# A change to a kernel

A Trainium2 kernel in raw Bass. Each change is traced through the code before it is run; then its result is given, and at the end why.

## The inputs

The reference program's inputs, by name, type and shape:

~~~text
x: float32 [16, 128, 256]
cond_2048: float32 [16, 256]
L0_cond_Wq: float32 [128, 128]
L0_cond_Wo: float32 [128, 128]
L1_cond_ada_w: float32 [256, 1536]
L1_cond_ada_b: float32 [1536]
L1_cond_qkv_w: float32 [256, 6144]
L1_cond_qkv_b: float32 [6144]
L1_cond_out_w: float32 [2048, 256]
L1_cond_out_b: float32 [256]
L1_cond_ffn_w1: float32 [256, 1024]
L1_cond_ffn_b1: float32 [1024]
L1_cond_ffn_w2: float32 [1024, 256]
L1_cond_ffn_b2: float32 [256]
~~~

## The kernel

This version passes the check below. Parts that the changes do not touch are left out, as marked.

~~~python
from contextlib import ExitStack
import concourse.bass as bass
from concourse import mybir
ALU = mybir.AluOpType
ACT = mybir.ActivationFunctionType
F32 = mybir.dt.float32
F32R = mybir.dt.float32r
I32 = mybir.dt.int32
AX_X = mybir.AxisListType.X
P = 128
B, T, DIM = 16, 128, 256
NH, DK = 8, 16
UNITS = B // 2 * 4
NEG = -1e30
H, DH = 16, 128
KT = DIM // P
# ... lines 17 to 19 left out
GB = 4
NG = B // GB
GT = GB * T
# ... lines 23 to 28 left out
SC = DH ** -0.5
# ... lines 30 to 33 left out
C_AQ, C_AK, C_BH, C_RA, C_RB, C_CA, C_CB, C_ID = 0, 1, 2, 3, 4, 5, 6, 8
def wait(eng, sem, value):
    if not isinstance(value, int) or value > 0:
        eng.wait_ge(sem, value)
def build(nc, x, cond, Wq, Wo, ada_w, ada_b, qkv_w, qkv_b, out_w, out_b, ffn_w1, ffn_b1, ffn_w2, ffn_b2, consts, out):
# ... lines 39 to 41 left out
    def sb(ctx, name, shape, dt=F32):
        return ctx.enter_context(nc.sbuf_tensor(name, shape, dt))
    with top:
# ... lines 45 to 58 left out
        psum = [top.enter_context(nc.psum_tensor(f"bank{i}", [P, 512], F32)) for i in range(4)]
# ... lines 60 to 65 left out
        kept = nc.dram_tensor("kept", (B, T, DIM), F32).ap()
        saved, act_x2, dve_x2 = (sem(n) for n in ("saved", "act_x2", "dve_x2"))
        norm2 = Norm(sem, sb, top, "two")
        x2f = sb(top, "x2f", [P, KT, B * T])
# ... lines 70 to 86 left out
        last = nc.scalar.activation(junk(b), X[:, bass.ds(g * GB + b, 1), :].rearrange("p o d -> p (o d)"), ACT.Identity,
                                    accum_out=norm.sums[:, b:b + 1])
# ... lines 89 to 96 left out
        last = nc.scalar.activation(junk(b), X[:, bass.ds(g * GB + b, 1), :].rearrange("p o d -> p (o d)"), ACT.Square,
                                    bias=norm.mean[:, b:b + 1], accum_out=norm.squares[:, b:b + 1])
# ... lines 99 to 117 left out
        last = dve.tensor_scalar(xn[:, b, :], X[:, bass.ds(g * GB + b, 1), :].rearrange("p o d -> p (o d)"),
                                 norm.mean[:, b:b + 1], norm.rst[:, b:b + 1], ALU.add, ALU.mult)
    return last
def first_block(nc, sem, sb, x, cond, Wq, Wo, ada_w, ada_b, qkv_w, qkv_b, out_w, out_b, ffn_b1, ffn_b2,
# ... lines 122 to 124 left out
    with ExitStack() as ctx:
# ... lines 126 to 161 left out
        NGR = UNITS // 4
        def run(eng, step):
            for n in range(-5, 4):
                step(n // 4, n % 4)
            with eng.Fori(1, NGR - 2) as g:
# ... lines 167 to 170 left out
        def unit(g, t, ahead):
            u = g * 4 + t + ahead
            if isinstance(u, int) and not 0 <= u < UNITS:
                return None, None
            return u, (t + ahead) % 4
        def pair(g):
            return not isinstance(g, int) or 0 <= g < NGR
        with nc.Block() as block:
            @block.sync
            def _(sp):
# ... lines 181 to 199 left out
                for dst, src, n in ((adab, ada_b, 12), (ob, out_b, KT), (b1, ffn_b1, MC), (b2, ffn_b2, KT)):
                    sp.dma_start(dst[:, :], src.rearrange("(n p) -> p n", p=P),
# ... lines 202 to 204 left out
                for c in range(W_COLS // CHUNK):
# ... lines 206 to 209 left out
                    if c < QKV_COLS // CHUNK:
                        k, n = divmod(c, 3 * INNER // CHUNK)
                        src = qkv_v[:, k, n * CHUNK:(n + 1) * CHUNK]
                        dst = stage[:, c % 2, :]
                    else:
                        n = c - QKV_COLS // CHUNK
                        src = outw_v[:, n * 4:n * 4 + 4, :]
                        dst = stage[:, c % 2, :].rearrange("p (h n) -> p h n", h=4)
                    if c % 2 == 0 and c // 2 + 1 < NGR:
                        mask(c // 2 + 1)
                    sp.dma_start(dst, src).then_inc(l_st[c % 2], 16)
                    if c % 2 == 1 and c // 2 + 1 < NGR:
                        statics(c // 2 + 1)
            @block.gpsimd
            def _(pool):
# ... lines 225 to 228 left out
                def step(g, t):
                    u, j = unit(g, t, 4)
                    if u is not None:
# ... lines 232 to 238 left out
                    if n is not None:
# ... lines 240 to 245 left out
            def _(pe):
# ... lines 247 to 302 left out
                def step(g, t):
# ... lines 304 to 307 left out
                    if isinstance(g, int) and g == -1 and t >= 2:
                        modulations(t - 2)
                    if u1 is not None:
# ... lines 311 to 321 left out
                    if u2 is not None:
                        wait(pe, pool_st, u2 + 1)
                        scores(u2, j2, 0)
                    if n is not None:
                        if t == 0:
                            wait(pe, act_v, g + 1)
                            wait(pe, act_o, 2 * g)
                            if isinstance(g, int) and g == 0:
# ... lines 330 to 332 left out
                    if u1 is not None:
                        wait(pe, dve_q2, u1 + 1)
                        shifted(u1, j1, 0)
                    if t < 2 and pair(g - 1):
                        wait(pe, act_o, 2 * g + t - 1)
                        if u1 is None:
                            wait(pe, *((dve_x, g - 1), (dve_ctx, 2 * g - 1))[t])
                        for half in range(2):
                            for qt in range(2):
                                last = nc.tensor.transpose(tbank[:, (2 * qt + half) * P:(2 * qt + half + 1) * P],
                                                           oT[:, t, (2 * half + qt) * P:(2 * half + qt + 1) * P], ident)
                        last.then_inc(pe_oT, 1)
                    if t == 2 and pair(g - 1):
                        wait(pe, dve_ctx, 2 * g)
                        for i in range(4):
                            last = nc.tensor.transpose(tbank[:, i * P:(i + 1) * P], ctxs[:, i, :], ident)
                        last.then_inc(pe_ctxT, 1)
                    if t == 3 and pair(g - 1):
                        wait(pe, act_ctxT, g)
                        nc.tensor.matmul(tbank[:, :], wqoT[:, 1, :], ctxT[:, :], start=True,
                                         stop=True).then_inc(pe_out, 1)
                    if u2 is not None:
                        scores(u2, j2, 1)
                    if t == 3 and pair(g + 1):
                        if pair(g - 1):
                            wait(pe, dve_x, g)
                        values(g + 1)
                    if u1 is not None:
                        shifted(u1, j1, 1)
                    if u5 is not None:
                        wait(pe, dve_st, u5)
                        if isinstance(u5, int) and u5 == 4:
                            pe.wait_ge(l_x, 16)
                        nc.tensor.matmul(vbank[:, :].rearrange("p (b d) -> p b d", b=2), wst[:, j5, :],
                                         X[:, bass.ds((g + (t + 5) // 4) * 2, 2), :], start=True,
                                         stop=True).then_inc(pe_proj, 1)
                run(pe, step)
            @block.scalar
            def _(act):
                act.wait_ge(l_cst, 16)
                nc.scalar.copy(identr[:, :], ident).then_inc(act_ident, 1)
                def sums(g, b):
                    wait(act, pe_pv, 4 * g + 4)
                    nc.scalar.copy(oT[:, b, :], O[b][:, :]).then_inc(act_o, 1)
                def step(g, t):
                    n, _ = unit(g, t, 0)
                    u, _ = unit(g, t, 1)
                    u4, _ = unit(g, t, 4)
                    if u4 is not None:
                        wait(act, pe_proj, u4 + 1)
                        nc.scalar.activation(hs[:, :], vbank[:, :], ACT.Identity,
                                             bias=cst[:, C_BH:C_BH + 1]).then_inc(act_h, 1)
                    if t == 0 and pair(g + 1):
                        wait(act, pool_st, 4 * g + 4)
                        wait(act, l_mb, 16 * (g + 2))
                        nc.scalar.activation(R[:, :], mb[:, :], ACT.Identity, bias=cst[:, C_RB:C_RB + 1],
                                             scale=cst[:, C_RA:C_RA + 1])
                        nc.scalar.activation(C[:, :], mb[:, :], ACT.Identity, bias=cst[:, C_CB:C_CB + 1],
                                             scale=cst[:, C_CA:C_CA + 1]).then_inc(act_rc, 1)
                    def exponentials(b):
                        wait(act, pe_st, 2 * u + b + 1)
                        if isinstance(u, int) and u == 0 and b == 0:
                            act.wait_ge(pe_ada, 2)
                        wait(act, pe_pv, u)
                        nc.scalar.activation(pt[:, b, :], ring[:, 2:4, :], ACT.Exp,
                                             scale=DK ** -0.5).then_inc(act_exp, 1)
                    if u is not None:
                        exponentials(0)
                    if t == 2 and pair(g - 1):
                        wait(act, pe_ctxT, g)
                        nc.scalar.copy(ctxT[:, :], tbank[:, :]).then_inc(act_ctxT, 1)
                    if t == 3 and pair(g):
                        sums(g, 0)
                    if n is not None:
                        wait(act, l_st[t // 2], 16 * (g + 1))
                        nc.scalar.copy(w_hi[:, bass.ds(n * 512, 512)],
                                       stage[:, t // 2, t % 2 * 512:t % 2 * 512 + 512]).then_inc(act_hi, 1)
                    if t == 3 and pair(g + 1):
                        wait(act, pe_v, g + 2)
                        if isinstance(g, int) and g == -1:
                            act.wait_ge(pool_set, 1)
                        nc.scalar.copy(V[:, :, :, 0:DK],
# ... lines 415 to 428 stand in the diff
                count = [0]
                def chain(ins):
                    count[0] += 1
                    ins.then_inc(set_done, 1)
                    dve.wait_ge(set_done, count[0])
                dve.wait_ge(pe_wT, 1)
                chain(dve.tensor_copy(wqoT[:, :, :], tbank[:, 0:256].rearrange("p (i n) -> p i n", i=2)))
                dve.tensor_copy(cndT[:, :, :], tbank[:, 256:256 + KT * B].rearrange("p (k n) -> p k n", k=KT)
                                ).then_inc(wT_done, 1)
                dve.wait_ge(pool_set, 1)
                wv = wst[:, :, :].rearrange("p j (s e d) -> p (j s) e d", s=2, d=DK)
                for slot in range(3):
                    last = dve.tensor_copy(wv[:, :, slot, :], wqoT[:, 0, :].rearrange("p (h d) -> p h d", h=NH))
                last.then_inc(wst_done, 1)
                def modulated():
                    dve.wait_ge(pe_ada, 2)
                    dve.wait_ge(l_small, 80)
                    chain(dve.tensor_tensor(ada[:, :, :], O[1][:, 0:12 * B].rearrange("p (m b) -> p m b", m=12),
                                            adab[:, :, None].to_broadcast([P, 12, B]), ALU.add))
                    chain(dve.tensor_scalar(ada[:, 2:4, :], ada[:, 2:4, :], 1.0, None, ALU.add))
                    chain(dve.tensor_scalar(ada[:, 8:10, :], ada[:, 8:10, :], 1.0, None, ALU.add))
                    chain(dve.tensor_tensor(gb1[:, :, :], ada[:, 4:6, :], ob[:, :, None].to_broadcast([P, KT, B]), ALU.mult))
                    chain(dve.tensor_tensor(gb2[:, :, :], ada[:, 10:12, :], b2[:, :, None].to_broadcast([P, KT, B]),
                                            ALU.mult))
                    dve.tensor_scalar(qb_s[:, :], qkvb[:, 0, :], SC, None, ALU.mult).then_inc(ada_done, 1)
                def step(g, t):
                    u, ju = unit(g, t, 1)
                    if u is not None:
                        wait(dve, pe_t, u + 1)
                        dve.tensor_tensor(qst2[:, :], tbank[:, :], qst[:, ju, :].bitcast(F32),
                                          ALU.add).then_inc(dve_q2, 1)
                    u2, _ = unit(g, t, 2)
                    def maxima(b):
                        wait(dve, pe_s, 2 * u2 + b + 1)
                        dst = mcol[:, 2 * b:2 * b + 2, :].rearrange("p q (s r) -> p s q r", s=2)[
                            :, :, :, ROWS_ONE + 1]
                        src = ring[:, 0:2, :].rearrange("p s (q k) -> p s q k", q=2)
                        dve.tensor_reduce(dst, src, AX_X, ALU.max, negate=True).then_inc(dve_max, 1)
                    if u2 is not None:
                        maxima(0)
                    u, ju = unit(g, t, 4)
                    if u is not None:
                        wait(dve, act_h, u + 1)
                        h = hs[:, :].bitcast(F32)
                        dve.scalar_tensor_tensor(qst[:, ju, :], h, cst[:, C_AQ:C_AQ + 1], vbank[:, :],
                                                 ALU.mult, ALU.add)
                        dve.scalar_tensor_tensor(kst[:, ju, :], h, cst[:, C_AK:C_AK + 1], vbank[:, :],
                                                 ALU.mult, ALU.add).then_inc(dve_st, 1)
                    if t < 2 and pair(g - 1):
                        wait(dve, pe_oT, 2 * g + t - 1)
                        ov = tbank[:, :].rearrange("p (h d) -> p h d", d=HP)
                        dve.reciprocal(rin[:, t, :], ov[:, :, DK]).then_inc(dve_rin, 1)
                        wait(dve, dve_rin, 2 * g + t - 1)
                        ctx_v = ctxs[:, 2 * t:2 * t + 2, :].rearrange("p q (f a n) -> p (q f) a n", f=2, a=2)
                        ov_v = ov.rearrange("p (x a e) d -> p x a e d", a=2, e=2)
                        rin_v = rin[:, t, :].rearrange("p (x a e) -> p x a e", a=2, e=2)
                        for a in range(2):
                            last = dve.tensor_tensor(ctx_v[:, :, (a + t) % 2, :].rearrange("p x (e d) -> p x e d", e=2),
                                                     ov_v[:, :, a, :, 0:DK],
                                                     rin_v[:, :, a, :, None].to_broadcast([P, 4, 2, DK]), ALU.mult)
                        last.then_inc(dve_ctx, 1)
                    if t == 3 and pair(g - 1):
                        wait(dve, pe_out, g)
                        xg = X[:, bass.ds(g * 2 - 2, 2), :]
                        dve.tensor_tensor(xg, tbank[:, :].rearrange("p (b d) -> p b d", b=2), xg,
                                          ALU.add).then_inc(dve_x, 1)
                    if u2 is not None:
                        maxima(1)
                    if isinstance(g, int) and g == -1 and t == 3:
# ... lines 498 to 504 stand in the diff
    terms = [(w, x, k) for k in ks for w, x in ((w_hi, x_hi), (w_hi, x_lo), (w_lo, x_hi))]
    for i, (w, x, k) in enumerate(terms):
        last = nc.tensor.matmul(bank, w(k), x(k), start=(start and i == 0), stop=(stop and i == len(terms) - 1))
    return last
def attention(nc, sem, sb, kept, saved, norm1, norm2, X, w_hi, w_lo, ada, gb1, qkvb, qb_s, ident,
              banks, ffn_w1, ffn_w2, x2f, act_x2, dve_x2):
    UN = NG * H
    Qb, Kb, Vb, Sb, Tb, Ob = banks[0:6]
    Yb = banks[6:8]
    with ExitStack() as ctx:
        x1f = sb(ctx, "x1f", [P, KT, GT])
        x1h = sb(ctx, "x1h", [P, KT, GT], F32R)
        x1l = sb(ctx, "x1l", [P, KT, GT], F32R)
        Q = sb(ctx, "Q", [P, 2, GT])
        K = sb(ctx, "K", [P, 2, GT])
        V = sb(ctx, "Vv", [P, 2, GB, 2 * DH])
        probs = sb(ctx, "probs", [P, 2, GB, T])
        pT = sb(ctx, "pT", [P, GT])
        oh = sb(ctx, "oh", [P, GT], F32R)
        ol = sb(ctx, "ol", [P, GT], F32R)
        yg = sb(ctx, "yg", [P, KT, GT])
        raw = sb(ctx, "raw", [P, 512])
        xn = yg[:, :, :].rearrange("p k (b d) -> p (k b) d", d=DIM)
        nm = sb(ctx, "nm", [P, 2, GB])
        sums = sb(ctx, "sums", [P, 2, GB])
        rinv = sb(ctx, "rinv", [P, 2, GB])
        (act_x1, dve_x1, pe_q, act_q, pe_k, act_k, pe_vv, dve_v, pe_sc, dve_mx, act_ex, dve_ri, pool_p, pe_pt, dve_pt,
         pe_o, act_oh, dve_ol, pe_y, act_y, dve_y, pe_yt, dve_xa, dve_n1, pe_n1, act_m1, dve_m1, dve_n2, pe_n2,
         act_m2, dve_m2, l_ffn, act_fhi, pool_flo) = (sem(n) for n in (
             "act_x1", "dve_x1", "pe_q", "act_q", "pe_k", "act_k", "pe_vv", "dve_v", "pe_sc", "dve_mx", "act_ex",
             "dve_ri", "pool_p", "pe_pt", "dve_pt", "pe_o", "act_oh", "dve_ol", "pe_y", "act_y", "dve_y", "pe_yt",
             "dve_xa", "dve_n1", "pe_n1", "act_m1", "dve_m1", "dve_n2", "pe_n2", "act_m2", "dve_m2", "l_ffn", "act_fhi",
             "pool_flo"))
        N1, N2 = (8, 9), (13, 14)
        def run(eng, step):
            step(-1, H - 1)
            for h in range(H):
                step(0, h)
            with eng.Fori(1, NG - 1) as g:
                for h in range(H):
                    step(g, h)
            for h in range(H):
                step(NG - 1, h)
            for h in range(4):
                step(NG, h)
        def unit(g, h, ahead):
            u = g * H + h + ahead
            if isinstance(u, int) and not 0 <= u < UN:
                return None
            return u
        def group(g):
            return not isinstance(g, int) or 0 <= g < NG
        with nc.Block() as block:
            @block.sync
            def _(sp):
                sp.dma_start(kept.rearrange("b p d -> p b d"), X[:, :, :]).then_inc(saved, 16)
                w2 = ffn_w2.rearrange("(c p) n -> p c n", p=P)
                for i in range(8):
                    if i:
                        sp.wait_ge(pool_flo, i)
                    k, half = divmod(i, 2)
                    if k < KT:
                        sp.dma_start(raw[:, :], ffn_w1[k * P:(k + 1) * P, half * 512:half * 512 + 512]
                                     ).then_inc(l_ffn, 16)
                    else:
                        c = (i - 2 * KT) * 2
                        sp.dma_start(raw[:, :].rearrange("p (c n) -> p c n", n=DIM), w2[:, c:c + 2, :]
# ... lines 572 to 587 stand in the diff
                        return lambda k: t[:, k * 3 * INNER + part * INNER + hd * DH:
                                           k * 3 * INNER + part * INNER + (hd + 1) * DH]
                    return products(nc, bank[:, :], w(w_hi), w(w_lo), lambda k: x1h[:, k, :], lambda k: x1l[:, k, :],
                                    True, True, range(KT))
                def step(g, h):
                    n, prev, nxt = unit(g, h, 0), unit(g, h, -1), unit(g, h, 1)
                    hn = (h + 1) % H
                    if prev is not None:
                        wait(pe, pool_p, prev + 1)
                        wait(pe, dve_pt, prev)
                        if h in (3, 4) and group(g - 1):
                            wait(pe, dve_xa, 2 * g + h - 4)
                        if h - 1 in N1 and group(g + 1):
                            wait(pe, (act_m1, dve_m1)[h - 1 - N1[0]], g + 2)
                        if h - 1 in N2 and group(g - 1):
                            wait(pe, (act_m2, dve_m2)[h - 1 - N2[0]], g)
                        for b in range(GB):
                            last = nc.tensor.transpose(Tb[:, b * T:(b + 1) * T], probs[:, (h + 1) % 2, b, :], ident)
                        last.then_inc(pe_pt, 1)
                    if n is not None:
                        wait(pe, act_q, n + 1)
                        wait(pe, act_k, n + 1)
                        wait(pe, act_ex, n)
                        for b in range(GB):
                            t = slice(b * T, (b + 1) * T)
                            last = nc.tensor.matmul(Sb[:, t], Q[:, h % 2, t], K[:, h % 2, t], start=True, stop=True)
                        last.then_inc(pe_sc, 1)
                    if nxt is not None:
                        if hn == 0:
                            wait(pe, dve_x1, g + 2)
                        project(Qb, 0, hn).then_inc(pe_q, 1)
                    if prev is not None:
                        wait(pe, dve_pt, prev + 1)
                        wait(pe, dve_v, prev + (2 if h % 2 else 1))
                        wait(pe, dve_ol, prev)
                        for b in range(GB):
                            last = nc.tensor.matmul(Ob[:, b * T:(b + 1) * T],
                                                    V[:, (h - 1) % H // 2 % 2, b, (h + 1) % 2 * DH:
                                                      ((h + 1) % 2 + 1) * DH],
                                                    pT[:, b * T:(b + 1) * T], start=True, stop=True)
                        last.then_inc(pe_o, 1)
                    if h in (2, 3) and group(g - 1):
                        wait(pe, act_y, g)
                        wait(pe, dve_y, g)
                        if h == 3:
                            wait(pe, dve_xa, 2 * g - 1)
                        for b in range(2):
                            for d in range(KT):
                                t0 = (2 * (h - 2) + b) * T
                                last = nc.tensor.transpose(Tb[:, b * DIM + d * P:b * DIM + (d + 1) * P],
                                                           yg[:, d, t0:t0 + T], ident)
                        last.then_inc(pe_yt, 1)
                    if h in N1 and group(g) and group(g + 1):
                        wait(pe, dve_n1, g + 2)
                        normalised(N1[0], h, pe_n1)
                    if h in N2 and group(g) and group(g - 1):
                        wait(pe, dve_n2, g)
                        normalised(N2[0], h, pe_n2)
                    if nxt is not None:
                        project(Kb, 1, hn).then_inc(pe_k, 1)
                        wait(pe, dve_v, nxt)
                        for i in range(2):
                            b = 2 * (hn % 2) + i
                            c0 = 2 * INNER + hn // 2 * 2 * DH
                            last = products(nc, Vb[:, i * 2 * DH:(i + 1) * 2 * DH],
                                            lambda k: x1h[:, k, b * T:(b + 1) * T],
                                            lambda k: x1l[:, k, b * T:(b + 1) * T],
                                            lambda k: w_hi[:, k * 3 * INNER + c0:k * 3 * INNER + c0 + 2 * DH],
                                            lambda k: w_lo[:, k * 3 * INNER + c0:k * 3 * INNER + c0 + 2 * DH],
                                            True, True, range(KT))
                        last.then_inc(pe_vv, 1)
                    if prev is not None:
                        hp = (h - 1) % H
                        wait(pe, dve_ol, prev + 1)
                        if hp == 0:
                            wait(pe, act_y, g)
                            wait(pe, dve_y, g)
                        for d in range(KT):
                            c = QKV_COLS + hp * DIM + d * P
                            last = products(nc, Yb[d][:, :], lambda k: w_hi[:, c:c + P], lambda k: w_lo[:, c:c + P],
                                            lambda k: oh[:, :], lambda k: ol[:, :], hp == 0, hp == H - 1, range(1))
                        last.then_inc(pe_y, 1)
                run(pe, step)
            @block.scalar
            def _(act):
                def modulate(dst, b0, scale, shift, done):
                    for k in range(KT):
                        for b in range(2):
                            last = nc.scalar.activation(dst(k, b), Tb[:, (2 * k + b) * P:(2 * k + b + 1) * P],
                                                        ACT.Identity, bias=ada[:, shift + k, bass.ds(b0 + b, 1)],
                                                        scale=ada[:, scale + k, bass.ds(b0 + b, 1)])
                    last.then_inc(done, 1)
                act.wait_ge(pe_n1, 1)
                modulate(lambda k, b: x1f[:, k, b * T:(b + 1) * T], 0, 2, 0, act_m1)
                def step(g, h):
                    n, prev, nxt = unit(g, h, 0), unit(g, h, -1), unit(g, h, 1)
# ... lines 684 to 689 stand in the diff
                        wait(act, pe_y, H * g)
                        for b in range(GB):
                            last = nc.scalar.activation(yg[:, 0, b * T:(b + 1) * T], Yb[0][:, b * T:(b + 1) * T],
                                                        ACT.Identity, bias=gb1[:, 0, bass.ds((g - 1) * GB + b, 1)],
                                                        scale=ada[:, 4, bass.ds((g - 1) * GB + b, 1)])
                        last.then_inc(act_y, 1)
                    if n is not None:
                        wait(act, dve_mx, n + 1)
                        wait(act, pe_pt, n - 1)
                        for b in range(GB):
                            last = nc.scalar.activation(probs[:, h % 2, b, :], Sb[:, b * T:(b + 1) * T], ACT.Exp,
                                                        bias=nm[:, h % 2, b:b + 1],
                                                        accum_out=sums[:, h % 2, b:b + 1])
                        last.then_inc(act_ex, 1)
                    if prev is not None:
                        wait(act, pe_o, prev + 1)
                        nc.scalar.activation(oh[:, :], Ob[:, :], ACT.Identity,
                                             bias=qkvb[:, 2, (h - 1) % H:(h - 1) % H + 1]).then_inc(act_oh, 1)
                    if h == N1[0] and group(g) and group(g + 1):
                        wait(act, pe_n1, 2 * g + 3)
                        wait(act, dve_x1, g + 1)
                        modulate(lambda k, b: x1f[:, k, b * T:(b + 1) * T], (g + 1) * GB, 2, 0, act_m1)
                    if h == N2[0] and group(g) and group(g - 1):
                        wait(act, pe_n2, 2 * g - 1)
                        modulate(lambda k, b: x2f[:, k, bass.ds((g - 1) * GT + b * T, T)],
                                 (g - 1) * GB, 8, 6, act_m2)
                    if isinstance(g, int) and g == NG and h == 0:
                        act.wait_ge(pe_vv, UN)
                        act.wait_ge(dve_m2, NG - 1)
                        nc.scalar.copy(w_hi[:, X2_COL:X2_COL + KT * B * T].rearrange("p (k t) -> p k t", k=KT)[
                            :, :, 0:GT], x2f[:, :, 0:GT]).then_inc(act_x2, 1)
                    if nxt is not None:
                        wait(act, pe_q, nxt + 1)
                        nc.scalar.activation(Q[:, hn % 2, :], Qb[:, :], ACT.Identity, bias=qb_s[:, hn:hn + 1],
                                             scale=SC).then_inc(act_q, 1)
                        wait(act, pe_k, nxt + 1)
                        nc.scalar.activation(K[:, hn % 2, :], Kb[:, :], ACT.Identity,
                                             bias=qkvb[:, 1, hn:hn + 1]).then_inc(act_k, 1)
                    if group(g) and group(g + 1):
                        if h == N1[0] - 4:
                            if group(g - 1):
                                wait(act, pe_yt, 2 * g)
                            row_sums(nc, norm1, X, g + 1, lambda b: xn[:, b, :])
                        if h == N1[0] - 3:
                            row_squares(nc, act, norm1, X, g + 1, lambda b: xn[:, b, :])
                    if group(g) and group(g - 1):
                        if h == N2[0] - 4:
                            wait(act, dve_xa, 2 * g)
                            if group(g + 1):
                                wait(act, pe_n1, 2 * g + 4)
                            row_sums(nc, norm2, X, g - 1, lambda b: xn[:, b, :])
                        if h == N2[0] - 3:
                            row_squares(nc, act, norm2, X, g - 1, lambda b: xn[:, b, :])
                    if isinstance(g, int) and g == NG - 1 and h >= H - 8:
                        i = h - (H - 8)
                        if i == 0:
                            act.wait_ge(pe_vv, UN - 8)
                        act.wait_ge(l_ffn, 16 * (i + 1))
                        c0 = FFN_BLOCKS[i // 2] + i % 2 * 512
                        nc.scalar.copy(w_hi[:, c0:c0 + 512], raw[:, :]).then_inc(act_fhi, 1)
# ... lines 750 to 765 stand in the diff
                    if h == H - 1 and group(g + 1):
                        wait(dve, act_x1, g + 2)
                        dve.tensor_tensor(x1l[:, :, :], x1f[:, :, :],
                                          x1h[:, :, :].bitcast(F32), ALU.subtract).then_inc(dve_x1, 1)
                    if prev is not None:
                        wait(dve, pe_pt, prev + 1)
                        dve.tensor_copy(pT[:, :], Tb[:, :]).then_inc(dve_pt, 1)
                    if h == 1 and group(g - 1):
                        wait(dve, pe_y, H * g)
                        for b in range(GB):
                            last = dve.tensor_scalar(yg[:, 1, b * T:(b + 1) * T], Yb[1][:, b * T:(b + 1) * T],
                                                     ada[:, 5, bass.ds((g - 1) * GB + b, 1)],
                                                     gb1[:, 1, bass.ds((g - 1) * GB + b, 1)], ALU.mult, ALU.add)
                        last.then_inc(dve_y, 1)
                    if n is not None:
                        wait(dve, pe_sc, n + 1)
                        dve.tensor_reduce(nm[:, h % 2, :], Sb[:, :].rearrange("p (b k) -> p b k", b=GB), AX_X,
                                          ALU.max, negate=True).then_inc(dve_mx, 1)
                        wait(dve, act_ex, n + 1)
                        dve.reciprocal(rinv[:, h % 2, :], sums[:, h % 2, :]).then_inc(dve_ri, 1)
                    if prev is not None:
                        wait(dve, act_oh, prev + 1)
                        dve.scalar_tensor_tensor(ol[:, :], Ob[:, :], qkvb[:, 2, (h - 1) % H:(h - 1) % H + 1],
                                                 oh[:, :].bitcast(F32), ALU.add, ALU.subtract).then_inc(dve_ol, 1)
                    if h == N1[1] and group(g) and group(g + 1):
                        wait(dve, pe_n1, 2 * g + 4)
                        modulate(lambda k, b: x1f[:, k, (2 + b) * T:(3 + b) * T], (g + 1) * GB + 2, 2, 0, dve_m1)
                    if h == N2[1] and group(g) and group(g - 1):
                        wait(dve, pe_n2, 2 * g)
                        modulate(lambda k, b: x2f[:, k, bass.ds((g - 1) * GT + (2 + b) * T, T)],
                                 (g - 1) * GB + 2, 8, 6, dve_m2)
                    if h in (2, 3) and group(g - 1):
                        wait(dve, pe_yt, 2 * g + h - 3)
                        if h == 2:
                            dve.wait_ge(saved, 16)
                        xg = X[:, bass.ds((g - 1) * GB + 2 * (h - 2), 2), :]
                        dve.tensor_tensor(xg, Tb[:, :].rearrange("p (b d) -> p b d", b=2), xg,
                                          ALU.add).then_inc(dve_xa, 1)
                    if nxt is not None:
                        wait(dve, pe_vv, nxt + 1)
                        dve.tensor_copy(V[:, hn // 2 % 2, 2 * (hn % 2):2 * (hn % 2) + 2, :],
                                        Vb[:, :].rearrange("p (b d) -> p b d", b=2)).then_inc(dve_v, 1)
                    if group(g) and group(g + 1):
                        if h == N1[0] - 4:
                            row_means(dve, norm1, g + 1)
                        if h == N1[0] - 2:
                            deviations(dve, norm1, g + 1)
                        if h == N1[0] - 1:
                            normal_rows(dve, norm1, xn, X, g + 1).then_inc(dve_n1, 1)
                    if group(g) and group(g - 1):
                        if h == N2[0] - 4:
                            row_means(dve, norm2, g - 1)
                        if h == N2[0] - 2:
                            deviations(dve, norm2, g - 1)
                        if h == N2[0] - 1:
                            normal_rows(dve, norm2, xn, X, g - 1).then_inc(dve_n2, 1)
                    if isinstance(g, int) and g == NG and h == 0:
                        x2 = [w[:, X2_COL:X2_COL + KT * B * T].rearrange("p (k t) -> p k t", k=KT)[:, :, 0:GT]
                              for w in (w_hi, w_lo)]
                        dve.wait_ge(act_x2, 1)
                        dve.tensor_tensor(x2[1], x2f[:, :, 0:GT], x2[0].bitcast(F32),
                                          ALU.subtract).then_inc(dve_x2, 1)
                run(dve, step)
            @block.gpsimd
            def _(pool):
                def step(g, h):
                    n = unit(g, h, 0)
                    if n is not None:
                        wait(pool, dve_ri, n + 1)
                        pool.tensor_tensor(probs[:, h % 2, :, :], probs[:, h % 2, :, :],
                                           rinv[:, h % 2, :, None].to_broadcast([P, GB, T]),
                                           ALU.mult).then_inc(pool_p, 1)
                    if isinstance(g, int) and g == NG - 1 and h >= H - 8:
                        i = h - (H - 8)
                        c0 = FFN_BLOCKS[i // 2] + i % 2 * 512
                        pool.wait_ge(act_fhi, i + 1)
                        pool.tensor_tensor(w_lo[:, c0:c0 + 512], raw[:, :], w_hi[:, c0:c0 + 512].bitcast(F32),
                                           ALU.subtract).then_inc(pool_flo, 1)
                run(pool, step)
def ffn(nc, sem, sb, kept, norm2, x2f, act_x2, dve_x2, X, w_hi, w_lo, ada, gb2, b1, ident, banks, out):
    UN = NG * MC
    Hb, Yb, Tb, Nb = banks[0:2], banks[2:4], banks[4:6], banks[6:8]
    x2 = [w[:, X2_COL:X2_COL + KT * B * T].rearrange("p (k t) -> p k t", k=KT) for w in (w_hi, w_lo)]
    hid = [w[:, HID_COL:HID_COL + 4 * GT].rearrange("p (s t) -> p s t", s=4) for w in (w_hi, w_lo)]
    with ExitStack() as ctx:
# ... lines 851 to 871 left out
        def unit(g, c, ahead):
            u = g * MC + c + ahead
            if isinstance(u, int) and not 0 <= u < UN:
                return None
            return u
        def group(g):
            return not isinstance(g, int) or 0 <= g < NG
        with nc.Block() as block:
            @block.tensor
            def _(pe):
                def step(g, c):
# ... lines 883 to 885 left out
                    if nxt is not None:
# ... lines 887 to 895 left out
                    if m is not None:
# ... lines 897 to 906 left out
                    if c == 1 and group(g - 1):
                        wait(pe, act_y2, g)
                        wait(pe, dve_y2, g)
                        for b in range(GB):
                            for d in range(KT):
                                last = nc.tensor.transpose(
                                    Tb[b // 2][:, b % 2 * DIM + d * P:b % 2 * DIM + (d + 1) * P],
                                    yg[:, d, b * T:(b + 1) * T], ident)
                        last.then_inc(pe_y2t, 1)
                    if isinstance(g, int) and g == 0 and c == 5:
                        pe.wait_ge(dve_n, 1)
                        for b in range(GB):
                            for k in range(KT):
                                last = nc.tensor.transpose(Nb[k][:, b * T:(b + 1) * T], xn[:, b, k * P:(k + 1) * P],
# ... lines 921 to 924 left out
            def _(act):
# ... lines 926 to 928 left out
                def step(g, c):
                    if c == 0 and group(g - 1):
                        wait(act, pe_f2, MC * g)
                        for b in range(GB):
                            last = nc.scalar.activation(yg[:, 0, b * T:(b + 1) * T], Yb[0][:, b * T:(b + 1) * T],
                                                        ACT.Identity, bias=gb2[:, 0, bass.ds((g - 1) * GB + b, 1)],
                                                        scale=ada[:, 10, bass.ds((g - 1) * GB + b, 1)])
                        last.then_inc(act_y2, 1)
                    nxt = unit(g, c, 2)
                    if nxt is not None:
# ... lines 939 to 945 left out
                    if isinstance(g, int) and g == 0 and c == 1:
                        row_sums(nc, norm2, X, NG - 1, lambda b: xn[:, b, :])
                    if isinstance(g, int) and g == 0 and c == 2:
                        row_squares(nc, act, norm2, X, NG - 1, lambda b: xn[:, b, :])
                    if isinstance(g, int) and g == 0 and c == 6:
                        act.wait_ge(pe_n, 1)
                        for b in range(GB):
                            t0 = (NG - 1) * GT + b * T
                            last = nc.scalar.activation(x2f[:, 0, t0:t0 + T], Nb[0][:, b * T:(b + 1) * T],
                                                        ACT.Identity, bias=ada[:, 6, B - GB + b:B - GB + b + 1],
                                                        scale=ada[:, 8, B - GB + b:B - GB + b + 1])
                        last.then_inc(act_m, 1)
                    if c == 3 and group(g + 1) and group(g):
                        if isinstance(g, int) and g + 1 == NG - 1:
# ... lines 960 to 963 left out
            def _(dve):
# ... lines 965 to 969 left out
                def step(g, c):
                    if c == 0 and group(g - 1):
                        wait(dve, pe_f2, MC * g)
                        for b in range(GB):
                            last = dve.tensor_scalar(yg[:, 1, b * T:(b + 1) * T], Yb[1][:, b * T:(b + 1) * T],
# ... lines 975 to 978 left out
                    if nxt is not None:
# ... lines 980 to 983 left out
                    if c == 1 and group(g - 1):
                        wait(dve, pe_y2t, g)
                        for i in range(2):
                            xg = X[:, bass.ds((g - 1) * GB + 2 * i, 2), :]
                            last = dve.tensor_tensor(xg, Tb[i][:, :].rearrange("p (b d) -> p b d", b=2), xg, ALU.add)
# ... lines 989 to 991 left out
                    if isinstance(g, int) and g == 0:
# ... lines 993 to 998 left out
                        if c == 6:
                            dve.wait_ge(pe_n, 1)
                            for b in range(GB):
                                t0 = (NG - 1) * GT + b * T
                                last = dve.tensor_scalar(x2f[:, 1, t0:t0 + T], Nb[1][:, b * T:(b + 1) * T],
# ... lines 1004 to 1034 left out
def kernel(**inputs):
# ... lines 1036 to 1047 left out
    out = nc.dram_tensor("out_dram", (B, T, DIM), F32, kind="ExternalOutput").ap()
# ... lines 1049 to 1051 left out
~~~

## The check

Each version is built for the chip and then run in the instruction-level simulator with its race detector on. The run must end, and the outputs must be finite and agree with the reference within bounds. A version can fail by a data race, a semaphore race, a deadlock, NaN or inf, wrong values, a read of memory that it has not written, or a refusal by the build. The simulator fills memory that was never written with NaN and refuses most reads of bytes that still belong to an earlier tile.

## Change 1, to the kernel above

~~~diff
--- before.py
+++ after.py
@@ -415,14 +415,14 @@
                                        tbank[:, :].rearrange("p (k h d) -> p k h d", k=4, h=NH)).then_inc(act_v, 1)
                     if t == 3 and pair(g):
                         sums(g, 1)
-                    if isinstance(g, int) and g == NGR - 1 and t == 1:
+                    if u is not None:
+                        exponentials(1)
+                    if isinstance(g, int) and g == NGR - 1 and t == 0:
                         act.wait_ge(pool_st, UNITS)
                         act.wait_ge(dve_x, 2)
                         row_sums(nc, norm1, X, 0, lambda b: (R, C)[b // 2][:, b % 2 * DIM:(b % 2 + 1) * DIM])
-                    if isinstance(g, int) and g == NGR - 1 and t == 2:
+                    if isinstance(g, int) and g == NGR - 1 and t == 1:
                         row_squares(nc, act, norm1, X, 0, lambda b: (R, C)[b // 2][:, b % 2 * DIM:(b % 2 + 1) * DIM])
-                    if u is not None:
-                        exponentials(1)
                 run(act, step)
             @block.vector
             def _(dve):
@@ -498,7 +498,7 @@
                         modulated()
                     if isinstance(g, int) and g == NGR - 1 and t == 1:
                         row_means(dve, norm1, 0)
-                    if isinstance(g, int) and g == NGR - 1 and t == 3:
+                    if isinstance(g, int) and g == NGR - 1 and t == 2:
                         deviations(dve, norm1, 0)
                 run(dve, step)
 def products(nc, bank, w_hi, w_lo, x_hi, x_lo, start, stop, ks):
@@ -572,16 +572,16 @@
                                      ).then_inc(l_ffn, 16)
             @block.tensor
             def _(pe):
-                def normalised(h0, h, done):
+                def normalised(h0, h, done, bank=Tb):
                     for k in range(KT):
                         for b in range(2):
-                            last = nc.tensor.transpose(Tb[:, (2 * k + b) * P:(2 * k + b + 1) * P],
+                            last = nc.tensor.transpose(bank[:, (2 * k + b) * P:(2 * k + b + 1) * P],
                                                        xn[:, 2 * (h - h0) + b, k * P:(k + 1) * P], ident)
                     last.then_inc(done, 1)
                 pe.wait_ge(dve_n1, 1)
                 normalised(0, 0, pe_n1)
+                normalised(0, 1, pe_n1, Ob)
                 pe.wait_ge(act_m1, 1)
-                normalised(0, 1, pe_n1)
                 pe.wait_ge(dve_m1, 1)
                 def project(bank, part, hd):
                     def w(t):
@@ -684,6 +684,7 @@
                     hn = (h + 1) % H
                     if h == H - 1 and group(g + 1):
                         wait(act, pe_vv, H * (g + 1))
+                        wait(act, act_m1, g + 2)
                         wait(act, dve_m1, g + 2)
                         nc.scalar.copy(x1h[:, :, :], x1f[:, :, :]).then_inc(act_x1, 1)
                     if h == 1 and group(g - 1):
@@ -750,16 +751,16 @@
                 run(act, step)
             @block.vector
             def _(dve):
-                def modulate(dst, b0, scale, shift, done):
+                def modulate(dst, b0, scale, shift, done, bank=Tb):
                     for k in range(KT):
                         for b in range(2):
-                            last = dve.tensor_scalar(dst(k, b), Tb[:, (2 * k + b) * P:(2 * k + b + 1) * P],
+                            last = dve.tensor_scalar(dst(k, b), bank[:, (2 * k + b) * P:(2 * k + b + 1) * P],
                                                      ada[:, scale + k, bass.ds(b0 + b, 1)],
                                                      ada[:, shift + k, bass.ds(b0 + b, 1)], ALU.mult, ALU.add)
                     last.then_inc(done, 1)
                 normal_rows(dve, norm1, xn, X, 0).then_inc(dve_n1, 1)
                 dve.wait_ge(pe_n1, 2)
-                modulate(lambda k, b: x1f[:, k, (2 + b) * T:(3 + b) * T], 2, 2, 0, dve_m1)
+                modulate(lambda k, b: x1f[:, k, (2 + b) * T:(3 + b) * T], 2, 2, 0, dve_m1, Ob)
                 def step(g, h):
                     n, prev, nxt = unit(g, h, 0), unit(g, h, -1), unit(g, h, 1)
                     hn = (h + 1) % H
~~~

### Trace

1. Hunks in order.
 - Scalar queue, first block: `exponentials(1)` goes ahead of the norm work. `row_sums(norm1, X, 0)` moves from t == 1 to t == 0 and `row_squares` from t == 2 to t == 1, at g = NGR - 1. Touched: R, C (as junk), X, `norm1`; waits `pool_st`, `dve_x`.
 - Vector queue: `deviations(dve, norm1, 0)` moves from t == 3 to t == 2.
 - PE, attention: `normalised` gains `bank=Tb`. The second prologue call writes `Ob` and runs before `pe.wait_ge(act_m1, 1)`.
 - Scalar, attention: `wait(act, act_m1, g + 2)` is added before the x1h copy.
 - Vector, attention: `modulate` gains `bank=Tb`; the prologue call reads `Ob`.

2. Constants: UNITS = 16 // 2 * 4 = 32, NGR = 8, so the tail group is g = 7. H = 16, NG = 4, GB = 4, T = 128.

3. Is it safe for `row_sums` to overwrite R and C at step (7,0)? The moved code keeps `act.wait_ge(pool_st, UNITS)`, 32. The regular writer of R and C waits `pool_st, 4 * g + 4` before its rewrite, so the pool's finished units are what release these buffers, and 32 is the last count. At g = 7 the regular writer is off, since `pair(8)` is false. The overwrite is guarded exactly as it was one step later.

4. X rows for group 0 are batches 0 to 3. The add on `X[:, bass.ds(g * 2 - 2, 2), :]` covers batches 0, 1 at g = 1 and 2, 3 at g = 2. `act.wait_ge(dve_x, 2)` covers both, and by (7,0) it is long met.

5. Can the scalar queue at (7,0) block what it waits for? The pool handles u = g*4 + t + 4, so u = 31 falls at step (6,3). The scalar queue's inputs there are already issued: `act_h` for u = 31 at (6,3), the R/C write for group 7 at (6,0), and `act_hi` for n up to 27. PE at (7,1) waits `pool_st, u2 + 1` = 32 before `scores(31, 0)`. The pool body is left out, but its shown role needs nothing issued by the scalar queue after (7,0)'s `exponentials(1)`, which now runs first. No cycle appears in the printed lines.

6. `row_squares` at (7,1) needs the means. `row_means(dve, norm1, 0)` is at the end of Vector step (7,1), and the details of both helpers' waits are left out.
 - Vector at (7,1) first does the q2 add (u = 30), `maxima(0)` and `maxima(1)` for u2 = 31, and the reciprocal and ctx products.
 - `maxima(1)` waits `pe_s` 64, from `scores(31, 1)`. PE issues that after `shifted(30, 0)` and the oT transposes, and before `shifted(30, 1)`. The transposes wait `act_o` 14, met at (6,3).
 - `shifted(30, 0)` can need ring banks freed by `exponentials(1)` of unit 29, which is at scalar (7,0), ahead of `row_sums`.
 So even if `shifted(30, 1)` needs the scalar exponentials of unit 30, those precede `row_squares` in (7,1). With `row_squares` before `exponentials(1)`, the scalar queue would hold unit 30's second half until the means were done.

7. `row_means` needs the sums, issued at scalar (7,0), a full step earlier. `deviations` at Vector (7,2) needs the squares, issued at scalar (7,1). Scalar (7,1) needs Vector only through (7,1). The order is sums (7,0), means (7,1), squares (7,1), deviations (7,2), each pointing backwards. The relative order of calls per engine is unchanged, so semaphore counts within `norm1` are too.

8. Exponentials moved earlier: `exponentials(1)` has its own waits, `pe_st` and `pe_pv`, and carries none from the norm calls. For t == 3, `sums(g, 1)` still precedes it. Nothing is lost there.

9. PE prologue in attention. `pe.wait_ge(dve_n1, 1)` covers all four xn blocks: `normalised(0, 0, ...)` reads 0 and 1, `normalised(0, 1, ...)` reads 2 and 3. The first writes columns 0 to 511 of Tb, the second the same columns of Ob. Tb is `banks[4]` and Ob `banks[5]`, which are separate banks. 512 fp32 fill one bank exactly.

10. Could scalar reads of Tb now collide with PE's second set? The scalar queue waits `pe_n1` 1, attached to the last transpose into Tb; the Trainium skill's TensorE page says matmuls start and complete in program order, so Tb is finished. PE then writes Ob only. Vector waits `pe_n1` 2, after the last Ob write. Scalar on Tb with Vector on Ob is a different-bank pair. Both increments come from one in-order engine, so a wait for 1 is met by the first and a wait for 2 needs both.

11. Reuse of the banks: PE still waits both `act_m1` 1 and `dve_m1` 1 before any step, so neither the first probs transposes into Tb nor the first values into Ob can overtake the reads. The later Ob matmuls use `start=True`, so the transposes leave no sum behind.

12. The removed ordering: formerly `dve_m1` implied `act_m1`, because PE held the second transposes until `act_m1`. The x1h copy reads all of x1f, including the halves the scalar engine itself wrote. Is that read now unordered? The line `wait(act, act_m1, g + 2)` orders it directly.
 Values: at (-1,15) it needs 1, from the prologue. At (0,15) it needs 2, from (0,8). At (1,15) and (2,15) it needs 3 and 4, from (1,8) and (2,8). At g = 3 the block is off by `group(4)`. Every increment precedes its wait on the same queue, so it cannot hang.

13. Other users of that implied order. Vector's x1l reads x1f after `act_x1`, which follows both waits. The scalar engine's next x1f write waits `dve_x1, g + 1`. Its xn junk write at (0,4), into yg's bytes, must follow PE's prologue reads: the scalar queue passed `dve_m1` 1, which Vector raised after `pe_n1` 2. In the prologue, scalar writes x1f blocks 0, 1 and Vector blocks 2, 3: disjoint bytes.

14. Operands: Vector `tensor_scalar` takes one PSUM tensor and two `[P, 1]` SBUF pointers of one dtype; only the bank differs. The defaults `bank=Tb` leave calls at N1 and N2 as they were. Both names are bound before the definitions.

15. Weighing: the riskiest new access is the x1h copy's read of x1f after the two halves became independent, closed by `wait(act, act_m1, g + 2)`. Second is the earlier norm work at g = 7, where the dependency chain runs backwards only. Remaining doubt lies in the left-out pool, `shifted` and norm helper bodies. The forecast is a pass.

Verdict before the run: it passes the check (chance of passing: 89 in 100).

### Result

The version passed the check.

## Why change 1 passed

A near version failed with a data race:

~~~text
RaceCondition: Single-core race (core 0)
READ(x1f) without proper synchronization with prior op WRITE(x1f) which is Activation instruction #187, but this READ is only synchronized with Activation instructions through #186.
Prior Instruction I-4408 : ACT Activation wait:S[pe_n1]>=1 out=[dt.float32@x1f_set:[[1024, 128], [1, 128]]] in=[dt.float32@ring_set:[[2048, 128], [1, 128]], dt.float32@ada_set:[[192, 128], [1, 1]], dt.float32@ada_set+32:[[192, 128], [1, 1]], 0] func=ActivationFunctionType.Identity 
Current Instruction I-4413 : ACT TensorCopy wait:S[dve_m1]>=1 out=[dt.float32r@x1h_set:[[1024, 128], [1, 1024]]] in=[dt.float32@x1f_set:[[1024, 128], [1, 1024]]]  update:S[act_x1]++1
~~~

From that version to this one:

~~~diff
--- before.py
+++ after.py
@@ -497,5 +497,5 @@
                     if isinstance(g, int) and g == -1 and t == 3:
                         modulated()
-                    if isinstance(g, int) and g == NGR - 1 and t == 0:
+                    if isinstance(g, int) and g == NGR - 1 and t == 1:
                         row_means(dve, norm1, 0)
                     if isinstance(g, int) and g == NGR - 1 and t == 2:
@@ -685,4 +685,5 @@
                     if h == H - 1 and group(g + 1):
                         wait(act, pe_vv, H * (g + 1))
+                        wait(act, act_m1, g + 2)
                         wait(act, dve_m1, g + 2)
                         nc.scalar.copy(x1h[:, :, :], x1f[:, :, :]).then_inc(act_x1, 1)
~~~

The place most easily broken is the copy `nc.scalar.copy(x1h[:, :, :], x1f[:, :, :])`. It reads all of x1f: two blocks written by Vector's prologue `modulate`, two by the scalar engine's own.

In the kernel before the change PE held the second `normalised` until `pe.wait_ge(act_m1, 1)`. So `pe_n1` 2, and after it `dve_m1` 1, implied that the scalar writes were complete. The change issues that second set, into Ob, before the wait, and the chain is cut. `wait(act, act_m1, g + 2)` restores the order directly; at (-1,15) its value is 1, raised by the prologue `modulate`.

The near version lacks that line. It also differs in a second line: `row_means(dve, norm1, 0)` runs at t == 0 instead of t == 1. That call stands in the first block, is handed `norm1` and not x1f, and is in neither instruction that the message names. The message pairs I-4408, an x1f write waiting `S[pe_n1]>=1`, with I-4413, the TensorCopy waiting only `S[dve_m1]>=1`, synchronized through #186 while the write is #187. The operands of I-4408 start at x1f offset 0 with scale at `ada_set+32`, so it is the first of the four writes (k = 0, b = 0).

The deciding rule, that the same engine's queue order does not complete a write for a later read, comes from the message. The Trainium skill's VectorE page supports it with same-engine stale reads measured on trn2, a ScalarE accumulator case among them. The near version on a chip: not run.

The trace in hindsight. The forecast was right. Step 12 decided it: it found that `dve_m1` used to imply `act_m1` and named the line that replaces this, with values 1, 2, 3 and 4, which recount correctly. Steps 5, 6 and 7 rested partly on left-out lines: the pool body, `shifted`, PE's unit offsets and the waits inside the norm helpers. The pass settles the doubt that the earlier norm work at g = 7 might deadlock or race in the simulator. It also settles there that Tb and Ob can be read by two engines at once and that `Ob` is free in the prologue.

To carry over. When a change lets two engines' halves of a buffer proceed independently, list every later read that relied on one half's semaphore implying the other. Check that a reader on the writing engine itself also waits for its own engine's writes.
